# A change to a kernel

A Trainium2 kernel in raw Bass. Each change is traced through the code before it is run; then its result is given, and at the end why.

## The inputs

From the reference program:

~~~python
kernel_name = 'mk_gnn_ffn_d2_gnn_r16_5592f5'
~~~

The reference program's inputs, by name, type and shape:

~~~text
x: float32 [3125, 256]
src: int32 [103125]
dst: int32 [103125]
L0_gnn_W: float32 [4, 64, 256]
L0_gnn_att: float32 [4, 128]
L0_ffn_sW1: float32 [256, 256]
L0_ffn_sb1: float32 [256]
L0_ffn_sW2: float32 [256, 128]
L0_ffn_sb2: float32 [128]
L0_ffn_sW3: float32 [128, 256]
L0_ffn_sb3: float32 [256]
L0_ffn_eW1: float32 [4, 256, 128]
L0_ffn_eb1: float32 [4, 128]
L0_ffn_eW2: float32 [4, 128, 64]
L0_ffn_eb2: float32 [4, 64]
L0_ffn_eW3: float32 [4, 64, 256]
L0_ffn_eb3: float32 [4, 256]
L0_ffn_gW: float32 [256, 4]
L0_ffn_gb: float32 [4]
L1_gnn_W1: float32 [256, 256]
L1_gnn_b1: float32 [256]
L1_gnn_W2: float32 [256, 256]
L1_gnn_b2: float32 [256]
L1_gnn_a: float32 [1]
L1_ffn_attention_mask: float32 [8, 1, 1, 256]
L1_ffn_wr: float32 [256, 1]
L1_ffn_br: float32 [1]
L1_ffn_w1: float32 [256, 1024]
L1_ffn_b1: float32 [1024]
L1_ffn_w2: float32 [1024, 256]
L1_ffn_b2: float32 [256]
~~~

## The kernel

This version passes the check below. Parts that the changes do not touch are left out, as marked.

~~~python
import concourse.bass as bass
from concourse import mybir
from contextlib import ExitStack, contextmanager
FP32 = mybir.dt.float32
BF16 = mybir.dt.bfloat16
FP32R = mybir.dt.float32r
I32 = mybir.dt.int32
ALU = mybir.AluOpType
ACT = mybir.ActivationFunctionType
AXX = mybir.AxisListType.X
N = 3125
P = 125
T = N // P
U = 5
F = 256
KF = F // 128
HEADS = 4
DH = F // HEADS
E = 103125
ROW = E // P
# ... lines 21 to 23 left out
WIN = 256
# ... lines 25 to 30 left out
QB = U * P
# ... lines 32 to 35 left out
D1 = DH + 1
W3 = 3 * D1
# ... lines 38 to 40 left out
MASK_SCALE = 2.0 ** 80
SPLIT = ((0, 112), (112, P))
# ... lines 43 to 48 left out
        def sb(name, shape, dt):
            return ctx.enter_context(nc.sbuf_tensor(name, shape, dt))
        def pb(name, shape, dt):
            return ctx.enter_context(nc.psum_tensor(name, shape, dt))
        def sem(name):
            sems.append(ctx.enter_context(nc.semaphore(name)))
            return sems[-1]
# ... lines 56 to 59 left out
                def _(sp):
                    for s in sems:
                        sp.sem_clear(s)
def batch_stats(v, X, st, mv, MV, i):
    for u in range(U):
        v.bn_stats(out=st[:, u, :], in_=X[:, bass.ds(i * U + u, 1), :].rearrange("p a f -> p (a f)"))
    v.drain()
    for u in range(U):
        v.bn_aggr(out=mv[:, u, :], in_=st[:, u, :])
    v.drain()
    v.tensor_copy(MV[:, bass.ds(i * U, U), :], mv[:, :, :])
    v.drain()
# ... lines 72 to 74 left out
def normalize_batch(v, X, H, MV, rstd, i, hready, t_ready, dve, first):
    for u in range(U):
# ... lines 77 to 79 left out
        v.tensor_scalar(H[:, u, :], X[:, bass.ds(t, 1), :].rearrange("p a f -> p (a f)"),
                        MV[:, bass.ds(t, 1), 0:1].rearrange("p a b -> p (a b)"),
                        rstd[:, bass.ds(t, 1)], ALU.subtract, ALU.mult).then_inc(hready, 1)
# ... lines 83 to 88 left out
            def _(pool):
                g = nc.gpsimd
                g.memset(k.ident[:, :], 0.0)
                g.memset(k.ones[:, :], 1.0)
                g.iota(iota_int[:, :], pattern=[[1, P]], base=0, channel_multiplier=0)
                g.drain()
                g.affine_select(out=k.ident[:, :], in_=k.ident[:, :], compare_op=ALU.not_equal, fill=1.0,
                                base=0, pattern=[[-1, 128]], channel_multiplier=1)
                g.tensor_copy(k.iota_row[:, :], iota_int[:, :])
                g.drain()
                g.tensor_copy(k.ident_bf[:, :], k.ident[:, :])
                g.drain()
def copy_transposed(act, a, ps_t, HT, t_ready, product_ready, ht_ready):
    def batch(i, first):
        for b, tiles in enumerate(BANKS):
# ... lines 104 to 107 left out
            a.activation(HT[:, :, tiles[0] * P:(tiles[0] + n) * P].rearrange("p q (u c) -> p u q c", c=P),
                         ps_t[:, b, 0:n * KF * P].rearrange("p (u q c) -> p u q c", u=n, c=P), ACT.Copy).then_inc(ht_ready, 1)
# ... lines 110 to 112 left out
def transpose_batch(pe, t_, k, H, ps_t, h_ready, ht_ready, t_ready, i, first):
    for b, tiles in enumerate(BANKS):
        if not first:
            pe.wait_ge(ht_ready, 3 * (i - 1) + b + 1)
        pe.wait_ge(h_ready, U * i + tiles[-1] + 1)
# ... lines 118 to 122 left out
def edges_and_projection_phase(k):
    nc = k.nc
    v, a, t_, g = nc.vector, nc.scalar, nc.tensor, nc.gpsimd
    NB = 2 * U
    with scope(nc) as (sb, pb, sem):
        X = k.arena[0:P, 2 * NB * ROW:2 * NB * ROW + 2 * T * F].bitcast(FP32).rearrange("p (t f) -> p t f", t=T)
        H = sb("h_batch", [P, U, F], FP32)
        HT = sb("hT_batch", [128, KF, QB], FP32)
        w_rows = sb("w_rows", [128, KF, F], FP32)
        wT = sb("wT", [128, KF, F], FP32)
        att_b = sb("att_b", [P, 2, HEADS, DH], FP32)
        st = sb("bn_st", [P, U, 6], FP32)
        mv = sb("bn_mv", [P, U, 2], FP32)
        MV = sb("bn_all", [P, T, 2], FP32)
        std = sb("std", [P, T], FP32)
        rstd = sb("rstd", [P, T], FP32)
        eps = sb("eps", [P, 1], FP32)
# ... lines 140 to 145 stand in the diff
        diag8 = sb("es_diag8", [2 * HEADS, 2 * HEADS], FP32)
        limits = sb("es_limits", [P, 2, HEADS], FP32)
        wide = sb("es_wide", [P, HEADS], FP32)
        wide1 = sb("es_wide1", [P, 1], FP32)
        ps_t = pb("ps_t", [128, 3, 512], FP32)
# ... lines 151 to 158 left out
        es_done, esT_psum, esT_done, es_stored = sem("es_done"), sem("esT_psum"), sem("esT_done"), sem("es_stored")
# ... lines 160 to 180 left out
        rows = k.arena[0:P, 0:2 * NB * ROW].bitcast(I32).rearrange("p (n c) -> p n c", n=NB)
# ... lines 182 to 195 left out
        lo = sb("lo", [P, U, WIN], FP32)
# ... lines 197 to 204 left out
        with nc.Block() as block:
            @block.sync
            def _(sp):
                for lo_, hi_ in SPLIT:
                    sp.dma_start(dst_i[lo_:hi_, :], k.dst.rearrange("(p c) -> p c", p=P)[lo_:hi_]).then_inc(loaded, 16)
                    sp.dma_start(src_i[lo_:hi_, :], k.src.rearrange("(p c) -> p c", p=P)[lo_:hi_]).then_inc(loaded, 16)
                for lo_, hi_ in ((0, 112), (112, P - 1)):
                    sp.dma_start(nxt_i[lo_:hi_, :], k.dst[1:1 + (P - 1) * ROW].rearrange("(p c) -> p c", c=ROW)[lo_:hi_]).then_inc(loaded, 16)
                sp.dma_start(nxt_i[P - 1:P, 0:ROW - 1], k.dst[E - ROW + 1:E].rearrange("(p c) -> p c", p=1)).then_inc(loaded, 16)
                sp.dma_start(nxt_i[P - 1:P, ROW - 1:ROW], k.dst[E - 1:E].rearrange("(p c) -> p c", p=1)).then_inc(loaded, 16)
                for lo_, hi_ in SPLIT:
                    sp.dma_start(X[lo_:hi_, :, :], k.x.rearrange("(t p) f -> p t f", p=P)[lo_:hi_]).then_inc(x_loaded, 16)
                sp.dma_start(w_rows[:, :, :],
                             k.L0_gnn_W.rearrange("h o i -> (h o) i").rearrange("(q r) i -> r q i", r=128)).then_inc(w_loaded, 16)
                for j in range(2):
                    sp.dma_start(att_b[:, j, :, :],
                                 k.L0_gnn_att[:, j * DH:(j + 1) * DH].unsqueeze(0).to_broadcast([P, HEADS, DH])).then_inc(att_loaded, 16)
# ... lines 222 to 224 left out
                for lo_, hi_ in SPLIT:
                    sp.dma_start(flat[0:E].rearrange("(p c) -> p c", p=P)[lo_:hi_], key[lo_:hi_, :]).then_inc(key_stored, 16)
                sp.dma_start(flat[E:SROWS * SEG].rearrange("(p c) -> p c", p=1), pad[:, :]).then_inc(key_stored, 16)
                with sp.Fori(0, U) as i:
                    sp.wait_ge(zs_ready, i + 1)
                    for u in range(U):
                        for lo_, hi_ in SPLIT:
                            sp.dma_start(k.z_dram[:, bass.ds(i * U + u, 1), lo_:hi_, :].rearrange("h a p c -> p (a h) c"),
# ... lines 233 to 240 stand in the diff
            def _(pool):
                g.iota(thr_i[:, 0:U], pattern=[[G * P, U]], base=0, channel_multiplier=G)
                g.iota(thr_i[:, U:NB], pattern=[[G * P, U]], base=G, channel_multiplier=G)
                g.iota(low_i[:, :], pattern=[[P, U]], base=0, channel_multiplier=1)
# ... lines 245 to 252 left out
                for j in range(NB):
                    g.indirect_dma_start(out=rows[:, j, :], out_offset=None, in_=k.dst.rearrange("(p c) -> p c", p=P),
                                         in_offset=bass.IndirectOffsetOnAxis(ap=row_i[:, j:j + 1], axis=0)).then_inc(rows_in, 16)
                pool.wait_ge(seg_ready, 1)
                pool.wait_ge(key_stored, 48)
                for j in range(U):
                    for s in range(NSEG):
                        g.indirect_dma_start(out=win[:, j, s * SEG:(s + 1) * SEG], out_offset=None, in_=k.key_dram,
                                             in_offset=bass.IndirectOffsetOnAxis(ap=seg_i[:, j, s:s + 1], axis=0)).then_inc(win_in, 16)
            @block.vector
            def _(dve):
# ... lines 264 to 271 left out
                v.nop().then_inc(key_ready, 1)
# ... lines 273 to 287 left out
                dve.sem_inc(z_free, 3)
                dve.wait_ge(x_loaded, 32)
                layernorm_stats(nc, dve, v, X, st, mv, MV)
                v.nop().then_inc(stats_done, 1)
# ... lines 292 to 323 left out
                def logits(i):
# ... lines 325 to 332 left out
                    v.nop().then_inc(zs_ready, 1)
                    for u in range(U):
                        for j in range(2):
                            v.tensor_tensor(out=prod[:, u, j, :, :], in0=z[:, u, :, 0:DH], in1=att_b[:, j, :, :], op=ALU.mult)
                    v.drain()
                    v.tensor_reduce(out=ered[:, :, :, :].rearrange("p u j h -> p (u j h)"),
                                    in_=prod[:, :, :, :, :].rearrange("p u j h o -> p (u j h) o"), axis=AXX, op=ALU.add)
                    v.drain()
                    v.tensor_copy(k.es[:, bass.ds(i * U, U), :], ered[:, :, 0, :])
                    v.tensor_copy(k.ed[:, bass.ds(i * U, U), :], ered[:, :, 1, :])
                    v.drain()
                normalize_batch(v, X, H, MV, rstd, 0, h_ready, t_ready, dve, True)
                with dve.Fori(1, U) as i:
# ... lines 346 to 352 stand in the diff
                v.tensor_scalar(ends[:, 1, :], ends[:, 1, :], -1.0, None, ALU.mult)
                v.drain().then_inc(ends_done, 1)
                dve.wait_ge(ends_psum, 1)
                v.tensor_reduce(out=ends8[:, :], in_=ps_w[0:2 * HEADS, 0, 0:P], axis=AXX, op=ALU.max)
                v.drain()
                v.tensor_scalar(diag8[:, :], k.ident[0:2 * HEADS, 0:2 * HEADS], ends8[:, 0:1], None, ALU.mult)
# ... lines 359 to 373 left out
                v.nop().then_inc(cut_ready, 1)
# ... lines 375 to 377 left out
            def _(act):
                act.sem_inc(zs_free, 32 * U)
                act.wait_ge(wt_psum, 1)
                a.activation(wT[:, :, :], ps_w[:, :, :], ACT.Copy)
                a.drain().then_inc(wt_ready, 1)
                act.wait_ge(stats_done, 1)
                a.activation(std[:, :], MV[:, :, 1], ACT.Sqrt, bias=eps[:, 0:1])
                a.drain().then_inc(std_done, 1)
                copy_transposed(act, a, ps_t, HT, t_ready, z_ready, ht_ready)
                act.wait_ge(esT_psum, 1)
                a.activation(esT[:, :, :].rearrange("r j p -> r (j p)"), ps_t[0:HEADS * T, 0, 0:2 * P], ACT.Copy)
                a.drain().then_inc(esT_done, 1)
            @block.tensor
            def _(pe):
# ... lines 392 to 404 left out
                def products(i):
                    for b, tiles in enumerate(BANKS):
                        pe.wait_ge(ht_ready, 3 * i + b + 1)
                        pe.wait_ge(z_free, 3 * i + b + 1)
                        for s, u in enumerate(tiles):
# ... lines 410 to 413 left out
                transpose_batch(pe, t_, k, H, ps_t, h_ready, ht_ready, t_ready, 0, True)
                with pe.Fori(1, U) as i:
                    transpose_batch(pe, t_, k, H, ps_t, h_ready, ht_ready, t_ready, i, False)
                    products(i - 1)
# ... lines 418 to 424 stand in the diff
                pe.wait_ge(diag_done, 1)
                t_.matmul(ps_w[0:P, 0, 0:2 * HEADS], k.ones[0:2 * HEADS, 0:P], diag8[:, :], start=True, stop=True)
                t_.drain().then_inc(limits_psum, 1)
                pe.wait_ge(cut_ready, 1)
                pe.wait_ge(esT_done, 1)
                transpose_cuts(t_, k, rq, lo, ps_q, ps_l)
                t_.drain().then_inc(cut_psum, 1)
def cut_keys(nc, v, low, win, rel, rq_i, rq, lo):
    for j in range(U):
        v.scalar_tensor_tensor(out=rel[:, j, :], in0=low[:, j:j + 1].to_broadcast([P, WIN]), scalar=-float(G * N),
# ... lines 435 to 451 left out
    for cut, ps in ((k.rowG, ps_q), (k.colG, ps_l)):
# ... lines 453 to 463 left out
NTB = (T + TQ - 1) // TQ
def zparts(k):
    return k.arena[:, :].rearrange("p (t h e c d) -> p t h e c d", t=T, h=HEADS, e=2, c=3)
def count_phase(k):
    nc = k.nc
    v, a, t_ = nc.vector, nc.scalar, nc.tensor
    with scope(nc) as (sb, pb, sem):
# ... lines 471 to 483 left out
        ps = pb("ps_hist", [128, 3, 2, 512], FP32)
# ... lines 485 to 489 left out
        with nc.Block() as block:
# ... lines 491 to 520 left out
            def _(pool):
                g = nc.gpsimd
                pool.wait_ge(exps_done, 1)
                with pool.Fori(0, T) as t:
# ... lines 525 to 527 left out
                    part = [zparts(k)[:, bass.ds(t, 1), :, :, c, :].rearrange("p a h e c -> p (a h) e c") for c in range(3)]
# ... lines 529 to 625 left out
def more_windows_phase(k, r):
    nc = k.nc
    v, t_, g = nc.vector, nc.tensor, nc.gpsimd
    with scope(nc) as (sb, pb, sem):
# ... lines 630 to 639 left out
        lo = sb("w_lo", [P, U, WIN], FP32)
# ... lines 641 to 645 left out
            def _(pool):
                g.iota(low_i[:, :], pattern=[[P, U]], base=0, channel_multiplier=1)
                g.iota(off_i[:, :, :], pattern=[[0, U], [1, NSEG]], base=0, channel_multiplier=0)
                g.drain()
                g.tensor_copy(low[:, :], low_i[:, :])
                g.tensor_copy(off[:, :, :], off_i[:, :, :])
                g.drain().then_inc(consts, 1)
                pool.wait_ge(seg_ready, 1)
                for j in range(U):
                    for s in range(NSEG):
                        g.indirect_dma_start(out=win[:, j, s * SEG:(s + 1) * SEG], out_offset=None, in_=k.key_dram,
                                             in_offset=bass.IndirectOffsetOnAxis(ap=seg_i[:, j, s:s + 1], axis=0)).then_inc(k.more_in, 16)
            @block.vector
            def _(dve):
                dve.wait_ge(consts, 1)
                v.tensor_scalar(k.base[:, :], k.base[:, :], float(NSEG), None, ALU.add)
                v.drain()
                v.tensor_tensor(out=seg_f[:, :, :], in0=off[:, :, :], in1=k.base[:, :].unsqueeze(2).to_broadcast([P, U, NSEG]), op=ALU.add)
                v.drain()
                v.tensor_scalar(seg_i[:, :, :], seg_f[:, :, :], float(SROWS - 1), None, ALU.min)
                v.drain().then_inc(seg_ready, 1)
                dve.wait_ge(k.more_in, 16 * U * NSEG * r)
                cut_keys(nc, v, low, win, rel, rq_i, rq, lo)
                v.nop().then_inc(cut_ready, 1)
                dve.wait_ge(cut_psum, 1)
                copy_cuts(v, k, ps_q, ps_l)
            @block.tensor
            def _(pe):
                pe.wait_ge(cut_ready, 1)
                transpose_cuts(t_, k, rq, lo, ps_q, ps_l)
                t_.drain().then_inc(cut_psum, 1)
# ... lines 677 to 683 left out
            def _(dve):
                nc.vector.memset(zero[:, :], 0.0)
                nc.vector.drain().then_inc(zero_set, 1)
            @block.sync
            def _(sp):
                sp.wait_ge(zero_set, 1)
                with sp.Fori(0, T) as t:
                    sp.dma_start(k.counts_low[bass.ds(t * P, P), :], zero[:, :]).then_inc(cleared, 16)
                sp.wait_ge(cleared, 16 * T)
def more_counts_phase(k):
    nc = k.nc
    v, t_ = nc.vector, nc.tensor
    with scope(nc) as (sb, pb, sem):
# ... lines 697 to 702 left out
        ps = pb("m_ps", [128, 2, 512], FP32)
# ... lines 704 to 708 left out
            def _(sp):
                sp.sem_inc(stored, 32)
                with sp.Fori(0, T) as i:
                    sp.wait_ge(stored, 32 * (i + 1))
                    sp.dma_start(high[:, :, :], tile(k.counts, i)).then_inc(in_done, 16)
                    sp.dma_start(low[:, :, :], tile(k.counts_low, i)).then_inc(in_done, 16)
                    sp.wait_ge(sum_done, i + 1)
                    sp.dma_start(tile(k.counts, i), high[:, :, :]).then_inc(stored, 16)
                    sp.dma_start(tile(k.counts_low, i), low[:, :, :]).then_inc(stored, 16)
                sp.wait_ge(stored, 32 * (T + 1))
# ... lines 719 to 745 left out
            def _(pe):
                with pe.Fori(0, T) as i:
                    for u in range(U):
                        pe.wait_ge(hot_done, U * i + u + 1)
                        for b, groups in enumerate(HB):
                            for s, gg in enumerate(groups):
                                for c in range(2):
                                    last = t_.matmul(ps[0:P, b, s * P:(s + 1) * P], col_hot[:, gg, :, c], row_hot[:, gg, :, c],
                                                     start=(c == 0), stop=(c == 1))
                        last.then_inc(hist_done, 1)
def transpose_counts_phase(k, name, counts, countsT, with_max):
    nc = k.nc
    v, t_ = nc.vector, nc.tensor
    with scope(nc) as (sb, pb, sem):
# ... lines 760 to 764 left out
        ps = pb(name + "ps", [128, NTB, 512], FP32)
# ... lines 766 to 770 left out
            def _(sp):
                sp.sem_inc(stored, 16)
                if with_max:
                    for h in range(HEADS):
                        sp.dma_start(es_row[:, h, :].rearrange("q (t p) -> q t p", p=P),
                                     k.es_dram[:, h, :].unsqueeze(0).to_broadcast([P, T, P])).then_inc(es_loaded, 16)
                with sp.Fori(0, T) as i:
                    sp.wait_ge(stored, 16 * (i + 1))
                    sp.dma_start(tile[:, :, :], counts.rearrange("(t p) d -> p t d", p=P)[:, :, bass.ds(i * P, P)]).then_inc(tile_in, 16)
                    sp.wait_ge(tr_done, i + 1)
                    sp.dma_start(countsT[bass.ds(i * P, P), :], tr[:, :]).then_inc(stored, 16)
                sp.wait_ge(stored, 16 * (T + 1))
            @block.tensor
            def _(pe):
                with pe.Fori(0, T) as i:
                    pe.wait_ge(tile_in, 16 * (i + 1))
                    for t in range(T):
                        last = t_.matmul(ps[0:P, t // TQ, (t % TQ) * P:(t % TQ + 1) * P], tile[:, t, :], k.ident_bf[0:P, 0:P],
                                         start=True, stop=True)
                    last.then_inc(tr_psum, 1)
# ... lines 791 to 814 left out
def gat_attend_phase(k, name, planes):
    nc = k.nc
    v, a, t_ = nc.vector, nc.scalar, nc.tensor
    TT = T * len(planes)
    RC, R1, R2 = 2, 3, 2
    NC = (N + 511) // 512
    NR = (T + 6) // 7
    with scope(nc) as (sb, pb, sem):
        ec = sb(name + "edge_max", [P, T, HEADS], FP32)
        has = sb(name + "has_edge", [P, T, HEADS], FP32)
        rows = sb(name + "row_terms", [P, 2, HEADS, T], FP32)
# ... lines 826 to 828 left out
        cnt = k.arena[0:P, 10 * N:(10 + RC) * N].rearrange("p (r n) -> p r n", r=RC)
# ... lines 830 to 832 left out
        sums = k.arena[0:D1, 8 * N:10 * N].bitcast(FP32)
        ps = pb(name + "ps_sums", [128, NC, 512], FP32)
        ps_t = pb(name + "ps_back", [128, 512], FP32)
# ... lines 836 to 839 left out
        exp_done, e2_free, w_done, pv_done = sem(name + "exp_done"), sem(name + "e2_free"), sem(name + "w_done"), sem(name + "pv_done")
        head_out, back_psum, back_out = sem(name + "head_out"), sem(name + "back_psum"), sem(name + "back_out")
        act_passed = sem(name + "act_passed")
        uses = [sum(1 for x in range(TT) if x % RC == s) for s in range(RC)]
        with nc.Block() as block:
# ... lines 845 to 896 left out
            def _(act):
# ... lines 898 to 912 left out
                def head(h, first):
# ... lines 914 to 919 left out
                    act.sem_inc(act_passed, 1)
                    for t in range(TT):
                        if t == 2 and not first:
                            head_sums(h - 1)
                        act.wait_ge(pv_done, TT * h + t + 1 - last_use(t, R1, TT) + TT)
                        act.sem_inc(act_passed, 1)
                        a.activation(e1[:, t % R1, :], row_b[:, bass.ds(h % 2, 1), 0, :].rearrange("p a n -> p (a n)"), ACT.Exp,
                                     bias=es_now[:, 0, t % T:t % T + 1]).then_inc(exp_done, 1)
                        act.wait_ge(e2_free, TT * h + t + 1 - last_use(t, R2, TT) + TT)
                        act.sem_inc(act_passed, 1)
                        a.activation(e2[:, t % R2, :], row_b[:, bass.ds(h % 2, 1), 1, :].rearrange("p a n -> p (a n)"), ACT.Exp,
                                     bias=es_now[:, 1, t % T:t % T + 1]).then_inc(exp_done, 1)
# ... lines 932 to 936 left out
            def _(pe):
# ... lines 938 to 949 left out
                def head(h, first):
                    for t in range(TT):
# ... lines 952 to 960 left out
                        last.then_inc(pv_done, 1)
# ... lines 962 to 968 left out
def gat_finish_phase(k):
    nc = k.nc
    v = nc.vector
    with scope(nc) as (sb, pb, sem):
        den = sb("den", [P, HEADS, T], FP32)
        st = sb("fin_bn_st", [P, U, 6], FP32)
        mv = sb("fin_bn_mv", [P, U, 2], FP32)
        x_in = sem("x_in_again")
        with nc.Block() as block:
            @block.sync
            def _(sp):
                sp.dma_start(k.X[:, :, :], k.x.rearrange("(t p) f -> p t f", p=P)).then_inc(x_in, 16)
            @block.vector
            def _(dve):
                v.tensor_scalar(den[:, :, :], k.acc[:, :, :, DH], 1e-16, None, ALU.max)
                v.drain()
                v.reciprocal(den[:, :, :], den[:, :, :])
                v.drain()
                for h in range(HEADS):
                    v.tensor_tensor(out=k.acc[:, h, :, 0:DH], in0=k.acc[:, h, :, 0:DH],
                                    in1=den[:, h, :].unsqueeze(2).to_broadcast([P, T, DH]), op=ALU.mult)
                v.drain()
                dve.wait_ge(x_in, 16)
                for h in range(HEADS):
                    v.tensor_tensor(out=k.X[:, :, h * DH:(h + 1) * DH], in0=k.X[:, :, h * DH:(h + 1) * DH],
# ... lines 994 to 1179 stand in the diff
    return ap.rearrange("(p a) -> p a", a=1)
def moe_phase(k):
    nc = k.nc
    v, a, t_ = nc.vector, nc.scalar, nc.tensor
    X = k.X
# ... lines 1185 to 1188 left out
    with scope(nc) as (sb, pb, sem):
        H = sb("h_moe", [P, U, F], FP32)
        HT = sb("hT_moe", [128, KF, QB], FP32)
        st = sb("bn_st_m", [P, U, 6], FP32)
        mv = sb("bn_mv_m", [P, U, 2], FP32)
        MV = k.MV
# ... lines 1195 to 1221 left out
        ps_t = pb("ps_tm", [128, 3, 512], FP32)
# ... lines 1223 to 1229 left out
        with nc.Block() as block:
# ... lines 1231 to 1340 left out
            def _(act):
# ... lines 1342 to 1345 left out
                def copies(i):
                    for b, tiles in enumerate(BANKS):
                        act.wait_ge(t_ready, 3 * i + b + 1)
                        n = len(tiles)
                        a.activation(HT[:, :, tiles[0] * P:(tiles[0] + n) * P].rearrange("p q (u c) -> p u q c", c=P),
                                     ps_t[:, b, 0:n * KF * P].rearrange("p (u q c) -> p u q c", u=n, c=P), ACT.Copy).then_inc(ht_ready, 1)
# ... lines 1352 to 1450 left out
def convolutions_phase(k, name, counts, countsT):
    nc = k.nc
    v, a, t_ = nc.vector, nc.scalar, nc.tensor
    X = k.X
    NS = U * len(counts)
    TB = NS * U
    NB = 4 * U
    RB, RF = 3, 5
    STEPS = [counts, countsT, counts, countsT]
    CUT = 112
    with scope(nc) as (sb, pb, sem):
        pa = sb(name + "parts_a", [P, T, X2], FP32R)
        pb_ = sb(name + "parts_b", [P, T, X2], FP32R)
        ROWS = [pa, pb_, pa, pb_]
# ... lines 1465 to 1473 left out
        num = sb(name + "num", [P, U], FP32)
# ... lines 1475 to 1477 left out
        bias = sb(name + "bias", [P, 2, F], FP32)
        slope = sb(name + "slope", [P, 1], FP32)
        st = sb(name + "bn_st", [P, U, 6], FP32)
        mv = sb(name + "bn_mv", [P, U, 2], FP32)
        ps = pb(name + "ps", [128, U, 512], FP32)
# ... lines 1483 to 1491 left out
        with nc.Block() as block:
# ... lines 1493 to 1508 left out
            def _(pool):
                for j in range(2):
                    pool.dma_start(W[:, j, :, :], k.args[f"L1_gnn_W{j + 1}"].rearrange("(q i) o -> i q o", i=128)).then_inc(w_in, 16)
                    pool.dma_start(bias[:, j, :], k.args[f"L1_gnn_b{j + 1}"].unsqueeze(0).to_broadcast([P, F])).then_inc(b_in, 16)
                pool.dma_start(slope[:, :], k.args["L1_gnn_a"].unsqueeze(0).to_broadcast([P, 1])).then_inc(b_in, 16)
# ... lines 1514 to 1561 left out
            def _(dve):
# ... lines 1563 to 1612 left out
                def rows_out(n, i):
                    rows = bass.ds(i * U, U)
# ... lines 1615 to 1647 left out
            def _(act):
# ... lines 1649 to 1653 left out
                def hi(n, i):
# ... lines 1655 to 1684 left out
def ffn_phase(k):
    nc = k.nc
    v, a, t_ = nc.vector, nc.scalar, nc.tensor
    X, wr = k.X, k.args
# ... lines 1689 to 1691 left out
    with scope(nc) as (sb, pb, sem):
        H = sb("f_h", [P, U, F], FP32)
        HT = sb("f_hT", [128, KF, QB], FP32)
        MV = k.MV
# ... lines 1696 to 1705 left out
        R = sb("f_rows", [P, T, F], FP32)
# ... lines 1707 to 1712 left out
        before = sb("f_before", [P, P], FP32)
# ... lines 1714 to 1717 left out
        ps_t = pb("f_ps_t", [128, 3, 512], FP32)
# ... lines 1719 to 1726 left out
        with nc.Block() as block:
# ... lines 1728 to 1745 left out
            def _(pool):
                nc.gpsimd.affine_select(out=before[:, :], in_=k.ones[0:P, 0:P], compare_op=ALU.is_gt, fill=0.0, base=0,
                                        pattern=[[-1, P]], channel_multiplier=1)
                nc.gpsimd.drain().then_inc(tri_done, 1)
            @block.vector
            def _(dve):
# ... lines 1752 to 1804 left out
                with dve.Fori(0, U) as i:
                    rows = bass.ds(i * U, U)
# ... lines 1807 to 1815 left out
            def _(act):
# ... lines 1817 to 1820 left out
                def copies(i):
                    for b, tiles in enumerate(BANKS):
                        act.wait_ge(t_ready, 3 * i + b + 1)
                        n = len(tiles)
                        a.activation(HT[:, :, tiles[0] * P:(tiles[0] + n) * P].rearrange("p q (u c) -> p u q c", c=P),
                                     ps_t[:, b, 0:n * KF * P].rearrange("p (u q c) -> p u q c", u=n, c=P), ACT.Copy).then_inc(ht_ready, 1)
                def hidden(i):
                    m = 0
                    for o in range(HB8):
                        for lo, n in HALVES:
                            act.wait_ge(f_done, I1 * i + m + 1)
                            a.activation(A[:, o, lo:lo + n], ps_f[:, m % 2, 0:n], ACT.Gelu_apprx_tanh, bias=b1[:, o:o + 1]).then_inc(f_out, 1)
# ... lines 1833 to 1853 left out
            def _(pe):
# ... lines 1855 to 1882 left out
                t_.transpose(ps_t[0:T, 0, 0:P], wt[:, :], k.ident[0:P, 0:P]).then_inc(wt_psum, 1)
# ... lines 1884 to 1890 left out
def enter_branch(nc):
    for engine in (nc.sync, nc.gpsimd, nc.vector, nc.scalar, nc.tensor):
        engine.nop()
def program(nc, **args):
    k = Env()
    k.nc = nc
    (k.x, k.src, k.dst, k.L0_gnn_W, k.L0_gnn_att) = (args[n] for n in ("x", "src", "dst", "L0_gnn_W", "L0_gnn_att"))
    k.args = args
    k.out = args["out"]
    def dram(name, shape, dt):
# ... lines 1901 to 1907 stand in the diff
    k.counts = dram("counts", [N, N], BF16)
    k.countsT = dram("countsT", [N, N], BF16)
    k.counts_low = dram("counts_low", [N, N], BF16)
    k.countsT_low = dram("countsT_low", [N, N], BF16)
    with scope(nc) as (sb, pb, sem):
        k.rows_in, k.win_in, k.more_in = sem("rows_in"), sem("win_in"), sem("more_in")
        k.ident = sb("ident", [128, 128], FP32)
# ... lines 1915 to 1918 left out
        k.ed = sb("ed", [P, T, HEADS], FP32)
# ... lines 1920 to 1924 left out
        k.MV = sb("row_stats", [P, T, 2], FP32)
        k.top = sb("es_top", [P, HEADS], FP32)
        k.es_mask = sb("es_mask", [P, T, HEADS], FP32)
        k.dst_exp = sb("dst_exp", [P, T, HEADS, 2], FP32)
        k.x_mem = sb("X", [128, T, F], FP32)
        k.X = k.x_mem[0:P]
# ... lines 1931 to 1981 left out
~~~

## The check

Each version is built for the chip and then run in the instruction-level simulator with its race detector on. The run must end, and the outputs must be finite and agree with the reference within bounds. A version can fail by a data race, a semaphore race, a deadlock, NaN or inf, wrong values, a read of memory that it has not written, or a refusal by the build. The simulator fills memory that was never written with NaN and refuses most reads of bytes that still belong to an earlier tile.

## Change 1, to the kernel above

~~~diff
--- before.py
+++ after.py
@@ -140,6 +140,7 @@
         z = sb("z_batch", [P, U, HEADS, DH + 1], FP32)
         prod = sb("prod", [P, U, 2, HEADS, DH], FP32)
         ered = sb("ered", [P, U, 2, HEADS], FP32)
+        ed_h = sb("ed_by_head", [P, HEADS, T], FP32)
         esT = sb("esT", [HEADS * T, 2, P], FP32)
         ends = sb("es_ends", [P, 2, HEADS], FP32)
         ends8 = sb("es_ends8", [2 * HEADS, 1], FP32)
@@ -233,8 +234,8 @@
                                          z[lo_:hi_, u, :, :]).then_inc(zs_free, 16)
                 sp.wait_ge(zs_free, 32 * (T + U))
                 sp.wait_ge(esT_done, 1)
-                for j, rows in enumerate((k.es_dram, k.ed_dram)):
-                    sp.dma_start(rows.rearrange("t h p -> (t h) p"), esT[:, j, :]).then_inc(es_stored, 16)
+                sp.dma_start(k.es_dram.rearrange("t h p -> (t h) p"), esT[:, 0, :]).then_inc(es_stored, 16)
+                sp.dma_start(k.ed_dram.rearrange("h t p -> (h t) p"), esT[:, 1, :]).then_inc(es_stored, 16)
                 sp.wait_ge(es_stored, 32)
                 sp.wait_ge(key_stored, 48)
             @block.gpsimd
@@ -346,7 +347,8 @@
                     normalize_batch(v, X, H, MV, rstd, i, h_ready, t_ready, dve, False)
                     logits(i - 1)
                 logits(U - 1)
-                v.nop().then_inc(es_done, 1)
+                v.tensor_copy(ed_h[:, :, :].rearrange("p h t -> p t h"), k.ed[:, :, :])
+                v.drain().then_inc(es_done, 1)
                 v.tensor_reduce(out=ends[:, 0, :], in_=k.es[:, :, :].rearrange("p t h -> p h t"), axis=AXX, op=ALU.max)
                 v.tensor_reduce(out=ends[:, 1, :], in_=k.es[:, :, :].rearrange("p t h -> p h t"), axis=AXX, op=ALU.min)
                 v.drain()
@@ -418,7 +420,7 @@
                 products(U - 1)
                 pe.wait_ge(es_done, 1)
                 t_.transpose(ps_t[0:HEADS * T, 0, 0:P], k.es[:, :, :].rearrange("p t h -> p (t h)"), k.ident[0:P, 0:P])
-                t_.transpose(ps_t[0:HEADS * T, 0, P:2 * P], k.ed[:, :, :].rearrange("p t h -> p (t h)"), k.ident[0:P, 0:P]).then_inc(esT_psum, 1)
+                t_.transpose(ps_t[0:HEADS * T, 0, P:2 * P], ed_h[:, :, :].rearrange("p h t -> p (h t)"), k.ident[0:P, 0:P]).then_inc(esT_psum, 1)
                 pe.wait_ge(ends_done, 1)
                 t_.transpose(ps_w[0:2 * HEADS, 0, 0:P], ends[:, :, :].rearrange("p j h -> p (j h)"), k.ident[0:P, 0:P])
                 t_.drain().then_inc(ends_psum, 1)
@@ -994,186 +996,193 @@
                                     in1=k.acc[:, h, :, 0:DH], op=ALU.add)
                 v.drain()
                 layernorm_stats(nc, dve, v, k.X, st, mv, k.MV)
+GROUPS = ((0, 4), (4, 4), (8, 4), (12, 4), (16, 4), (20, 5))
+RING = 3
 def gat_separable_phase(k):
     nc = k.nc
-    v, a, t_, g = nc.vector, nc.scalar, nc.tensor, nc.gpsimd
-    R = 2 * U
-    CHUNKS = ((0, 1), (2, 3, 4))
+    v, a, t_ = nc.vector, nc.scalar, nc.tensor
+    NM = len(GROUPS)
+    SLOTS = U
     BANK = ((0, 1, 2, 3, 4), (5, 6, 7, 3, 4))
+    ORDER = (3, 4, 0, 1, 2)
     SHARED, OWN = (3, 4), (0, 1, 2)
-    LAST = {3: 2 * U - 1, 4: 2 * U, 0: U * U - 2, 1: U * U - 1, 2: U * U}
+    SETS = U * HEADS
     with scope(nc) as (sb, pb, sem):
         cnt = sb("cnt_block", [P, T, QB], BF16)
-        ed_b = sb("ed_rows", [P, 2, HEADS, QB], FP32)
-        kinds = sb("kinds", [P, R, 2, QB], BF16)
-        sums = sb("set_sums", [P, U, 2, 3, D1], FP32)
-        tot = sb("set_tot", [P, U, 2, D1], FP32)
-        dst_now = sb("dst_now", [P, U, 2], FP32)
+        ed_b = sb("ed_rows", [P, HEADS, QB], FP32)
+        kinds = sb("kinds", [P, RING * SLOTS, 2, QB], BF16)
+        slope = sb("set_slope", [P, U, W3], FP32)
+        both = sb("set_both", [P, U, W3], FP32)
         num = sb("set_num", [P, U, D1], FP32)
+        den = sb("set_den", [P, U, 1], FP32)
         st = sb("set_bn_st", [P, U, 6], FP32)
         mv = sb("set_bn_mv", [P, U, 2], FP32)
-        x_now = sb("set_x", [P, U, DH], FP32)
-        den = sb("set_den", [P, U, 1], FP32)
         ps = pb("ps_sets", [128, 8, 512], FP32)
         x_in = sem("x_in_again")
-        cnt_in = [sem(f"cnt_in{i}") for i in range(U)]
-        ed_in = sem("ed_in")
-        mask_done, kinds_done, pv_done = sem("mask_done"), sem("kinds_done"), sem("pv_done")
-        shared_copied, own_copied = sem("set_shared_copied"), sem("set_own_copied")
-        combined, act_passed = sem("set_combined"), sem("act_passed")
-        num_done, den_done, x_done = sem("num_done"), sem("den_done"), sem("x_done")
-        SETS = U * HEADS
-        def slot(h, i, s):
-            return U * ((h + i) % 2) + s
+        cnt_in = [sem(f"cnt_in{m}") for m in range(NM)]
+        ed_in = [sem(f"ed_in{h}") for h in range(HEADS)]
+        mask_done, kinds_done, group_done = sem("mask_done"), sem("kinds_done"), sem("group_done")
+        bank_done, slope_done, bank_free = sem("bank_done"), sem("slope_done"), sem("bank_free")
+        act_passed = sem("act_passed")
+        def slots(m):
+            first = SLOTS * (m % RING)
+            return first, first + GROUPS[m][1]
         with nc.Block() as block:
             @block.sync
             def _(sp):
-                sp.sem_inc(pv_done, U * R)
-                sp.sem_inc(shared_copied, len(SHARED))
-                sp.sem_inc(own_copied, 2 * len(OWN))
-                sp.sem_inc(combined, 1)
-                sp.sem_inc(kinds_done, T)
-                sp.sem_inc(ed_in, 32)
-                def load(j):
-                    sp.wait_ge(ed_in, 32 * HEADS * j + 32)
-                    for h in range(HEADS):
-                        for lo_, hi_ in SPLIT:
-                            sp.dma_start(ed_b[lo_:hi_, bass.ds(j % 2, 1), h, :].rearrange("q a (t p) -> q (a t) p", p=P),
-                                         k.ed_dram[bass.ds(j * U, U), h, :].unsqueeze(0).to_broadcast([hi_ - lo_, U, P])).then_inc(ed_in, 16)
-                    for i in range(U):
-                        sp.wait_ge(kinds_done, HEADS * T * j + (i + 1) * U)
-                        for lo_, hi_ in SPLIT:
-                            sp.dma_start(cnt[lo_:hi_, i * U:(i + 1) * U, :],
-                                         k.counts.rearrange("(t p) d -> p t d", p=P)[lo_:hi_, i * U:(i + 1) * U, bass.ds(j * QB, QB)]).then_inc(cnt_in[i], 16)
-                load(0)
+                sp.sem_inc(group_done, RING)
+                sp.sem_inc(bank_free, 2 * U)
+                def load_ed(j, h):
+                    for lo_, hi_ in SPLIT:
+                        sp.dma_start(ed_b[lo_:hi_, h, :],
+                                     k.ed_dram[h, bass.ds(j * U, U), :].rearrange("(a t) p -> a (t p)", a=1).to_broadcast([hi_ - lo_, QB]))\
+                            .then_inc(ed_in[h], 16)
+                def load_cnt(j, m):
+                    t0, n = GROUPS[m]
+                    for lo_, hi_ in SPLIT:
+                        sp.dma_start(cnt[lo_:hi_, t0:t0 + n, :],
+                                     k.counts.rearrange("(t p) d -> p t d", p=P)[lo_:hi_, t0:t0 + n, bass.ds(j * QB, QB)]).then_inc(cnt_in[m], 16)
+                load_ed(0, 0)
+                for m in range(NM):
+                    load_cnt(0, m)
+                    if 0 < m < HEADS:
+                        load_ed(0, m)
                 for lo_, hi_ in SPLIT:
                     sp.dma_start(k.X[lo_:hi_, :, :], k.x.rearrange("(t p) f -> p t f", p=P)[lo_:hi_]).then_inc(x_in, 16)
                 with sp.Fori(1, U) as j:
-                    load(j)
+                    for h in range(HEADS - 1):
+                        sp.wait_ge(mask_done, T * (HEADS * (j - 1) + h + 1))
+                        load_ed(j, h)
+                    for m in range(NM):
+                        if m == NM - 2:
+                            sp.wait_ge(mask_done, T * HEADS * j)
+                            load_ed(j, HEADS - 1)
+                        sp.wait_ge(kinds_done, T * (HEADS * j - 1) + sum(GROUPS[m]))
+                        load_cnt(j, m)
             @block.scalar
             def _(act):
-                def masks(j, h, i):
+                def scaled(j, h, some):
                     q = HEADS * j + h
-                    for chunk in CHUNKS:
-                        whole = i in (1, 2)
-                        act.wait_ge(pv_done, U * (T * q + U * i + (U if whole else chunk[-1] + 1)))
+                    for u in some:
+                        pos = ORDER.index(u)
+                        act.wait_ge(bank_free, U * q + U + pos + 1)
                         act.sem_inc(act_passed, 1)
-                        for s in chunk:
-                            a.activation(kinds[:, slot(h, i, s), 0, :], ed_b[:, bass.ds(j % 2, 1), h, :].rearrange("p a d -> p (a d)"),
-                                         ACT.Relu, scale=MASK_SCALE, bias=k.es_mask[:, U * i + s, h:h + 1]).then_inc(mask_done, 1)
-                def copies(q, half):
-                    act.wait_ge(combined, q + 1)
-                    for u in SHARED:
-                        act.wait_ge(pv_done, U * T * q + U * U * (U - 1) + LAST[u] + U * R)
-                        a.activation(sums[:, u, :, :, :].rearrange("p e c d -> p (e c d)"), ps[0:P, BANK[half][u], 0:2 * W3],
-                                     ACT.Copy).then_inc(shared_copied, 1)
+                        act.wait_ge(bank_done, U * q + pos + 1)
+                        act.sem_inc(act_passed, 1)
+                        a.activation(slope[:, u, :], ps[0:P, BANK[h % 2][u], W3:2 * W3], ACT.Copy,
+                                     scale=k.dst_exp[:, bass.ds(U * j + u, 1), h, 1:2].rearrange("p a e -> p (a e)")).then_inc(slope_done, 1)
+                def masks(j, h, m, part):
+                    t0, n = GROUPS[m]
+                    if m == 0 and part[0] == 0:
+                        act.wait_ge(ed_in[h], 32 * (j + 1))
+                        act.sem_inc(act_passed, 1)
+                    if part[0] == 0:
+                        act.wait_ge(group_done, NM * (HEADS * j + h) + m + 1)
+                        act.sem_inc(act_passed, 1)
+                    for s in range(*part):
+                        a.activation(kinds[:, slots(m)[0] + s, 0, :], ed_b[:, h, :], ACT.Relu, scale=MASK_SCALE,
+                                     bias=k.es_mask[:, t0 + s, h:h + 1]).then_inc(mask_done, 1)
                 def block_masks(j, first):
-                    act.wait_ge(ed_in, 32 * HEADS * (j + 1) + 32)
-                    act.sem_inc(act_passed, 1)
                     for h in range(HEADS):
-                        for i in range(U):
-                            masks(j, h, i)
-                            if i == 0 and not (first and h == 0):
-                                copies(HEADS * j + h - 1, (h - 1) % 2)
+                        before = None if first and h == 0 else (j, h - 1) if h else (j - 1, HEADS - 1)
+                        for m in range(NM):
+                            n = GROUPS[m][1]
+                            if m == 1 and before:
+                                masks(j, h, m, (0, 2))
+                                scaled(*before, SHARED)
+                                masks(j, h, m, (2, n))
+                                scaled(*before, OWN)
+                            else:
+                                masks(j, h, m, (0, n))
                 block_masks(0, True)
                 with act.Fori(1, U) as j:
                     block_masks(j, False)
-                copies(SETS - 1, 1)
+                scaled(U - 1, HEADS - 1, ORDER)
             @block.vector
             def _(dve):
+                def make_kinds(j, h, m):
+                    q = HEADS * j + h
+                    t0, n = GROUPS[m]
+                    lo, hi = slots(m)
+                    if h == 0:
+                        dve.wait_ge(cnt_in[m], 32 * (j + 1))
+                    dve.wait_ge(mask_done, T * q + t0 + n)
+                    v.tensor_tensor(out=kinds[:, lo:hi, 0, :], in0=kinds[:, lo:hi, 0, :], in1=cnt[:, t0:t0 + n, :], op=ALU.min)
+                    v.drain()
+                    v.tensor_tensor(out=kinds[:, lo:hi, 1, :], in0=cnt[:, t0:t0 + n, :], in1=kinds[:, lo:hi, 0, :],
+                                    op=ALU.subtract).then_inc(kinds_done, n)
+                def add_full(j, h, some):
+                    q = HEADS * j + h
+                    for u in some:
+                        dve.wait_ge(slope_done, U * q + ORDER.index(u) + 1)
+                        v.scalar_tensor_tensor(out=both[:, u, :], in0=ps[0:P, BANK[h % 2][u], 0:W3],
+                                               scalar=k.dst_exp[:, bass.ds(U * j + u, 1), h, 0:1].rearrange("p a e -> p (a e)"),
+                                               in1=slope[:, u, :], op0=ALU.mult, op1=ALU.add).then_inc(bank_free, 1)
+                def add_parts():
+                    v.tensor_reduce(out=num[:, :, :], in_=both[:, :, :].rearrange("p u (c d) -> p u d c", c=3), axis=AXX, op=ALU.add)
+                    v.drain()
+                    v.tensor_scalar(den[:, :, :], num[:, :, DH:D1], 1e-16, None, ALU.max)
+                    v.drain()
+                    v.reciprocal(den[:, :, :], den[:, :, :])
+                    v.drain()
+                def add_to_x(j, h):
+                    for u in range(U):
+                        x = k.X[:, bass.ds(U * j + u, 1), h * DH:(h + 1) * DH].rearrange("p a d -> p (a d)")
+                        v.scalar_tensor_tensor(out=x, in0=num[:, u, 0:DH], scalar=den[:, u, :], in1=x, op0=ALU.mult, op1=ALU.add)
+                    v.drain()
                 def block_kinds(j, first):
                     for h in range(HEADS):
-                        q = HEADS * j + h
-                        for i in range(U):
-                            if h == 0:
-                                dve.wait_ge(cnt_in[i], 32 * (j + 1))
-                            if i == 3 and not (first and h == 0):
-                                reciprocals(q - 1)
-                            if i == 4 and h == 1 and not first:
-                                stats(j - 1)
-                            if i == 1 and not (first and h == 0):
-                                copies(q - 1, (h - 1) % 2)
-                            for chunk in CHUNKS:
-                                dve.wait_ge(mask_done, T * q + U * i + chunk[-1] + 1)
-                                lo, n = slot(h, i, chunk[0]), len(chunk)
-                                tiles = cnt[:, U * i + chunk[0]:U * i + chunk[0] + n, :]
-                                v.tensor_tensor(out=kinds[:, lo:lo + n, 0, :], in0=kinds[:, lo:lo + n, 0, :], in1=tiles, op=ALU.min)
-                                v.drain()
-                                v.tensor_tensor(out=kinds[:, lo:lo + n, 1, :], in0=tiles, in1=kinds[:, lo:lo + n, 0, :],
-                                                op=ALU.subtract).then_inc(kinds_done, n)
-                def copies(q, half):
-                    dve.wait_ge(combined, q + 1)
-                    for u in OWN:
-                        dve.wait_ge(pv_done, U * T * q + U * U * (U - 1) + LAST[u] + U * R)
-                        v.tensor_copy(sums[:, u, :, :, :].rearrange("p e c d -> p (e c d)"), ps[0:P, BANK[half][u], 0:2 * W3])\
-                            .then_inc(own_copied, 1)
-                def reciprocals(q):
-                    dve.wait_ge(num_done, q + 1)
-                    v.tensor_scalar(den[:, :, :], num[:, :, DH:D1], 1e-16, None, ALU.max)
-                    v.drain()
-                    v.reciprocal(den[:, :, :], den[:, :, :])
-                    v.drain().then_inc(den_done, 1)
-                def stats(j):
-                    dve.wait_ge(x_done, HEADS * (j + 1))
-                    batch_stats(v, k.X, st, mv, k.MV, j)
-                block_kinds(0, True)
+                        before = None if first and h == 0 else (j, h - 1) if h else (j - 1, HEADS - 1)
+                        for m in range(NM):
+                            if before:
+                                if m == 1:
+                                    add_full(*before, SHARED)
+                                if m == 2:
+                                    add_full(*before, OWN)
+                                if m == 3:
+                                    v.drain()
+                                    add_parts()
+                                if m == 4:
+                                    add_to_x(*before)
+                            if m == 5 and h == 0 and not first:
+                                batch_stats(v, k.X, st, mv, k.MV, j - 1)
+                            make_kinds(j, h, m)
+                block_kinds_first = block_kinds
+                dve.wait_ge(x_in, 32)
+                block_kinds_first(0, True)
                 with dve.Fori(1, U) as j:
                     block_kinds(j, False)
-                copies(SETS - 1, 1)
-                reciprocals(SETS - 1)
-                stats(U - 1)
+                add_full(U - 1, HEADS - 1, ORDER)
+                v.drain()
+                add_parts()
+                add_to_x(U - 1, HEADS - 1)
+                batch_stats(v, k.X, st, mv, k.MV, U - 1)
             @block.tensor
             def _(pe):
                 parts = zparts(k)
                 with pe.Fori(0, U) as j:
                     for h in range(HEADS):
                         q = HEADS * j + h
-                        for i in range(U):
-                            banks = [(0, 1, 2), (3, 4)] if i == 0 else [(3, 4), (0, 1, 2)] if i == U - 1 else [range(U)]
-                            for turn, some in enumerate(banks):
-                                for s in range(U):
-                                    t = U * i + s
-                                    for chunk in CHUNKS:
-                                        if turn == 0 and s == chunk[0]:
-                                            pe.wait_ge(kinds_done, T * q + U * i + chunk[-1] + 1 + T)
+                        for m, (t0, n) in enumerate(GROUPS):
+                            pe.wait_ge(kinds_done, T * q + t0 + n)
+                            turns = [OWN, SHARED] if m == 0 else [SHARED, OWN] if m == NM - 1 else [range(U)]
+                            for some in turns:
+                                for s in range(n):
+                                    t = t0 + s
                                     for u in some:
-                                        bank = ps[0:P, BANK[h % 2][u]]
                                         if t == 0:
-                                            if u in SHARED:
-                                                pe.wait_ge(shared_copied, len(SHARED) * q + SHARED.index(u) + 1)
-                                            else:
-                                                pe.wait_ge(own_copied, len(OWN) * q + u + 1)
+                                            pe.wait_ge(bank_free, U * q + ORDER.index(u) + 1 + (U if u in SHARED else 0))
                                         for e in range(2):
-                                            last = t_.matmul(bank[:, e * W3:(e + 1) * W3], kinds[:, slot(h, i, s), e, u * P:(u + 1) * P],
+                                            last = t_.matmul(ps[0:P, BANK[h % 2][u], e * W3:(e + 1) * W3],
+                                                             kinds[:, slots(m)[0] + s, e, u * P:(u + 1) * P],
                                                              parts[:, t, h, e, :, :].rearrange("p c d -> p (c d)"),
                                                              start=(t == 0 and e == 0), stop=(t == T - 1 and e == 1))
-                                        last.then_inc(pv_done, 1)
-            @block.gpsimd
-            def _(pool):
-                pool.wait_ge(x_in, 32)
-                with pool.Fori(0, U) as j:
-                    with pool.Fori(0, HEADS) as h:
-                        pool.wait_ge(shared_copied, len(SHARED) * (HEADS * j + h + 2))
-                        pool.wait_ge(own_copied, len(OWN) * (HEADS * j + h + 3))
-                        g.tensor_tensor(out=tot[:, :, :, :], in0=sums[:, :, :, 1, :], in1=sums[:, :, :, 2, :], op=ALU.add)
-                        g.tensor_copy(dst_now[:, :, :], k.dst_exp[:, bass.ds(U * j, U), bass.ds(h, 1), :].rearrange("p t h e -> p t (h e)"))
-                        g.drain()
-                        g.tensor_tensor(out=tot[:, :, :, :], in0=tot[:, :, :, :], in1=sums[:, :, :, 0, :], op=ALU.add)
-                        g.drain().then_inc(combined, 1)
-                        g.tensor_tensor(out=tot[:, :, :, :], in0=tot[:, :, :, :],
-                                        in1=dst_now[:, :, :].unsqueeze(3).to_broadcast([P, U, 2, D1]), op=ALU.mult)
-                        g.drain()
-                        g.tensor_tensor(out=num[:, :, :], in0=tot[:, :, 0, :], in1=tot[:, :, 1, :], op=ALU.add)
-                        g.drain().then_inc(num_done, 1)
-                        pool.wait_ge(den_done, HEADS * j + h + 1)
-                        g.tensor_tensor(out=num[:, :, 0:DH], in0=num[:, :, 0:DH], in1=den[:, :, :].to_broadcast([P, U, DH]), op=ALU.mult)
-                        g.drain()
-                        g.tensor_copy(x_now[:, :, :], k.X[:, bass.ds(U * j, U), bass.ds(h * DH, DH)])
-                        g.drain()
-                        g.tensor_tensor(out=num[:, :, 0:DH], in0=num[:, :, 0:DH], in1=x_now[:, :, :], op=ALU.add)
-                        g.drain()
-                        g.tensor_copy(k.X[:, bass.ds(U * j, U), bass.ds(h * DH, DH)], num[:, :, 0:DH])
-                        g.drain().then_inc(x_done, 1)
+                                        if t == T - 1:
+                                            last.then_inc(bank_done, 1)
+                            if m < NM - 1:
+                                last.then_inc(group_done, 1)
+                            else:
+                                t_.nop().then_inc(group_done, 1)
 HALF = (QB + 1) // 2
 HALVES = [(0, HALF), (HALF, QB - HALF)]
 def column(ap):
@@ -1901,7 +1910,7 @@
         return nc.dram_tensor(name, shape, dt, kind="Internal").ap()
     k.z_dram = dram("z_dram", [HEADS, T, P, DH + 1], FP32)
     k.es_dram = dram("es_dram", [T, HEADS, P], FP32)
-    k.ed_dram = dram("ed_dram", [T, HEADS, P], FP32)
+    k.ed_dram = dram("ed_dram", [HEADS, T, P], FP32)
     k.key_dram = dram("key_dram", [SROWS, SEG], FP32)
     k.rows_dram = dram("rows_dram", [2, HEADS, T, P], FP32)
     k.wt_dram = dram("wt_dram", [T, P], FP32)
~~~

### Trace

1. Hunks in order.
 - Edges phase: new SBUF `ed_h` [P, HEADS, T] FP32, 400 bytes a partition.
 - Edges `sync`: the `ed_dram` store becomes `"h t p -> (h t) p"` from `esT[:, 1, :]`.
 - Edges `vector`: `v.nop().then_inc(es_done, 1)` becomes a copy into `ed_h` and `v.drain().then_inc(es_done, 1)`.
 - Edges `tensor`: the second transpose reads `ed_h`.
 - `gat_separable_phase`: rewritten. Six `GROUPS`, a ring of three areas of five slots in `kinds`, semaphores `group_done`, `bank_done`, `slope_done`, `bank_free`, lists `cnt_in` and `ed_in`. The gpsimd block is gone.
 - `program`: `ed_dram` is [HEADS, T, P].

2. The `ed` layout. `logits` ends with a drain after writing `k.ed`, so the copy into `ed_h` reads finished data. `out=ed_h...rearrange("p h t -> p t h")` puts (t, h) at column h*25+t. The drain carries `es_done`, and PE waits on it. The transpose yields row h*25+t, stored as `(h t) p`: consistent. The separable reader `k.ed_dram[h, bass.ds(j * U, U), :]` gives five contiguous rows of 125, merged to [1, 625] and broadcast over partitions. Any other reader of `ed_dram` would be in omitted lines.

3. Space. `ed_b` falls from 20000 to 10000 bytes; `kinds` grows from 10*2*625*2 = 25000 to 37500. `sums` 7800, `tot` 2600, `dst_now` 40 and `x_now` 1280 go; `slope` and `both` add 5*195*4 = 3900 each. Net -1420 bytes. `ps` is still 8 banks, and 2*W3 = 390 columns fit in 512. The edges total cannot be formed, and its growth is 400 bytes.

4. Loads. `ed_in[h]` gets 32 per block and ACT waits `32 * (j + 1)`: both DMAs in full. Reload for j=1, h=0 waits `mask_done` >= 25, the end of set 0's masks; h=3 waits 100. `cnt` for j=1, m=0 waits `kinds_done` >= 25*3+4 = 79, the end of group 0 in set 3; for m=5 it is 75+25 = 100. The increment sits on the subtract, the last reader of `cnt`, and the preceding `min` was drained. No reload can overtake a reader.

5. The ring. ACT at global group g waits `group_done` >= g+1 with 3 preloaded, so groups 0..g-3 are finished, and 6 % 3 = 0 keeps the areas aligned across sets. Trips: g=0 needs 1 (preload); g=3 needs 4, which is group 0 done; g=119 needs 120, which is group 116 done. PE done with a group implies DVE done with it through `kinds_done`. DVE rewrites follow `mask_done`.

6. Suspicion: the last group of a set uses `t_.nop().then_inc(group_done, 1)`. The Trainium skill's PSUM page says an increment on a trailing nop is not a completion signal. Does ACT then overwrite slots of group 5 while a matmul still reads them? Ring area 2 is rewritten at m=2 of the next set. Before that, at m=1, ACT runs `scaled(*before, OWN)`, whose `act.wait_ge(bank_done, U * q + pos + 1)` for u=2 needs the increment on the very last matmul of group 5. Matmuls complete in program order, so all reads of area 2 have ended. Closed by `bank_done`.

7. The same nop against group 4: masks (0, 2) of m=1 come before the `bank_done` waits, and wait for the count of group 4. Could the nop supply that count early? The nop is issued after 50 matmuls of group 5, with as many weight loads, some 100 instructions against a 64-deep PE queue, and group 4's last matmul is ahead of all of them. On that count group 4 has completed when the nop issues. A detector that leaves a nop unordered with earlier matmul increments would object here; this is a residue, not a certain fault.

8. Banks. `bank_free` starts at 10. PE for OWN at set q waits 5q+pos+1, which is set q-2's release; SHARED adds 5, set q-1's release. With four heads, h%2 equals q%2, so the alternate banks match. Set 0: 3 to 5 for OWN and 6, 7 for SHARED, all preloaded. Set 1 SHARED u=3: 11, the first release from set 0. Set 19 SHARED u=3: 101, the first release of set 18. ACT's wait 5q+5+pos+1 guards `slope` against set q-1's reader: correct.

9. Order of `bank_done`. The last group's turns are `[SHARED, OWN]` and t=24 comes last in each, so the order is 3, 4, 0, 1, 2, equal to `ORDER`. ACT reads columns 195..389 after that, then DVE reads 0..194 of the same bank only after `slope_done`, and PE rewrites only after DVE's `bank_free`. No two engines meet in one bank.

10. Accumulation: only t=0, e=0 has start. It clears the bank's bits, so e=1 overwrites its separate columns first and adds later. Other sets use the bank only after release.

11. Deadlock test at set 1. ACT does m=0, half of m=1, then waits `bank_done` of set 0; PE's group 5 needs masks already issued. DVE does m=0 and waits `slope_done` for SHARED, which ACT supplies after two masks. PE's m=0 SHARED turn waits for DVE's release, which precedes DVE's m=1 kinds. ACT finishes m=1, does OWN, and DVE takes OWN at m=2. No circle.

12. DVE arithmetic. `both` is complete for five u before `v.drain()` and `add_parts`; the reduce view `p u d c` sums three parts. Drains separate `num`, `den` and X updates. `batch_stats(j - 1)` at m=5, h=0 follows the last head's `add_to_x` at m=4. X is awaited by `dve.wait_ge(x_in, 32)`. Index e=0 pairs with columns 0..194 and `dst_exp` 0, and e=1 with the slope part, as before.

13. Legality: `scalar_tensor_tensor` has one PSUM tensor input, and its scalar is [P, 1]. ACT takes scale as a [P, 1] pointer, which the ScalarE page allows. All SBUF inputs start at partition 0.

14. Weighing: counts, ring and banks close. The riskiest access is ACT's rewrite of `kinds` after the nop increment, closed for group 5 by `act.wait_ge(bank_done, U * q + pos + 1)` and for group 4 by the queue count in step 7. The forecast is a pass, with a semaphore race from that nop as the main alternative.

Verdict before the run: it passes the check (chance of passing: 70 in 100).

### Result

The version failed with a semaphore race.

~~~text
SemaphoreRace: PE (I-8331) increments semaphore 197:group_done from 8 to 9 and is not ordered after Activation (I-6382)'s wait for it >= 7, which can be met by PE (I-8234) (incremented it to 7) and also by this update: on hardware the wait may pass after either.
~~~

## Trying a fix

Step 7 raised this fault. With three preloaded, group 3 raises `group_done` to 7, group 4 to 8, and group 5's `t_.nop()` to 9; ACT's wait for 7 is set 1, m=0. The nop follows no completion of the matmuls of groups 3 to 5. A `t_.drain()` carrying the increment supplies that order.

~~~diff
--- before.py
+++ after.py
@@ -1183,5 +1183,5 @@
                                 last.then_inc(group_done, 1)
                             else:
-                                t_.nop().then_inc(group_done, 1)
+                                t_.drain().then_inc(group_done, 1)
 HALF = (QB + 1) // 2
 HALVES = [(0, HALF), (HALF, QB - HALF)]
~~~

The drain completes only after all earlier matmuls, so its increment comes after those to 7 and 8, in every set. Counts stay at six per set, and no bytes are added. The drain waits for nothing outside PE, so no circle of waits arises. The remaining risk is a second fault hidden behind the first, in the rewritten bank handshake, the loads or the values; the counts recounted in steps 4, 5 and 8 hold. Chance of passing: 85 in 100.

The patched version passed the check.

The patched version passed, so the increment on the drain orders `group_done` well enough for the check, and no second fault showed. It was not run on a chip. The patch cures the fault. What it gives up is overlap: at each set's end PE must finish its matmuls before it starts the next set's. The rest of the change stands, and the check reports no fault in it.

## Why change 1 failed

By the Trainium skill's PSUM page, the sequencer runs a nop once earlier instructions are dispatched, so its increment is no completion signal. An increment that a wait did not count, and that could stand in for one it did, is safe only when ordered after that wait or after the increments it counted. Before the change PE raised `pv_done` only on matmuls. Whether a chip would let ACT overwrite `kinds` too early is unclear. For the wait for 7, 90 matmuls (groups 4 and 5) follow group 3's last one, against a 64-deep queue. For the wait for 8 only the 50 of group 5 follow group 4's last one, which is fewer than 64 unless their weight loads also take entries.

The trace in hindsight. Step 7 had the fault in hand and then dismissed it with "some 100 instructions against a 64-deep PE queue", leaving "a residue, not a certain fault". A queue capacity is no ordering edge, and the check has a race detector that wants one. The step also tested only group 4's count, while the first exposed threshold belongs to group 3. Step 14 repeats the error where it calls group 4 closed "by the queue count in step 7".

Step 5 had already assumed the answer: "so groups 0..g-3 are finished" holds only if every increment follows the previous group's completion, which the nop's does not. Listing each increment of a set beside ACT's first threshold in the next set would have shown that no wait places the nop after that one.

Step 6 is sound: `bank_done` does protect area 2's data, but the race is on the semaphore. The counts in steps 3, 4 and 8 recompute correctly.

To carry over. When a nop raises a counting semaphore that its engine's other instructions also raise, ask for every threshold whether the nop's early increment could stand in for one of theirs that is still missing, and require an order after that wait or after the increments it counts; queue depth is not such an order.
